# Cross-attention and top-2 mixture-of-experts layer, pipelined over eight batches

A Trainium2 kernel in raw Bass, and a series of changes to it. Each change is traced through the code, then its result is given.

Eight batches pass through a software pipeline: each call of `step(p, a, b, c, d)` works on up to five consecutive batches at different stages, in 16 slots on the tensor, scalar and vector engines. The tensor engine first computes scores for the row maximum (`max_scores`, read by `reduce_max` on the vector engine), then transposed scores with the negated maximum added as extra contraction rows (`scores`, read by `exps` on the scalar engine). Queries and keys are split into bf16 parts that travel through DRAM scratch, with transfers issued by the sync engine in `write_scratch`, `read_stacks` and `max_rows`. Attention output feeds a residual, a top-2 router and eight experts whose results `add_experts` accumulates and `finish` adds to `x_all`. All ordering between engines comes from hand-counted semaphores, with values such as `count(a, UNITS, v)` equal to 16 times the batch number plus an offset.

## The inputs

The reference program's inputs, by name, type and shape:

~~~text
x: float32 [8, 256, 128]
ctx_1024: float32 [8, 512, 128]
mask_BxSxS2_bf0: bool [8, 256, 512]
g_xattn: float32 [1]
g_ffn: float32 [1]
L0_xattn_W_Q: float32 [128, 128]
L0_xattn_W_K: float32 [128, 128]
L0_xattn_W_V: float32 [128, 128]
L0_xattn_W_O: float32 [128, 128]
L0_ffn_Wg: float32 [128, 8]
L0_ffn_W1: float32 [8, 128, 256]
L0_ffn_b1: float32 [8, 256]
L0_ffn_W2: float32 [8, 256, 128]
L0_ffn_b2: float32 [8, 128]
~~~

## The kernel

This version passes the check below. Parts that the changes do not touch are left out, as marked.

~~~python
from contextlib import ExitStack
import concourse.bass as bass
from concourse import mybir
F32 = mybir.dt.float32
BF16 = mybir.dt.bfloat16
U8 = mybir.dt.uint8
U32 = mybir.dt.uint32
I32 = mybir.dt.int32
ALU = mybir.AluOpType
ACT = mybir.ActivationFunctionType
AX_X = mybir.AxisListType.X
P = 128
B = 8
S = 256
S2 = 512
D = 128
H = 16
DK = D // H
QT = S // P
KC = S2 // P
PAIRS = H // 2
E = 8
HC = 2
VW = 32
UNITS = 2 * PAIRS
GROUPS = 4
SCALE = 1.0 / float(DK) ** 0.5
EPS = 1e-5
MASKED = -1e30
TWO_ONES = 1.0 + 0x3F80 * 2.0 ** -23
LOWEST = -1e29
Q_RUNS = [(0, 3, 1), (0, 2, 1), (0, 1, 1)]
K_RUNS = [(0, 1, 3), (1, 1, 2), (2, 1, 1)]
TERMS = 6
QK_ROWS = TERMS * DK
M_ROWS = 2
SCRATCH_DMAS = 2 * len(Q_RUNS)
STACK_DMAS = 2 * 2
MAX_DMAS = 2
HALF = PAIRS // 2
MX_UNITS = [(i, qt) for i in range(PAIRS) for qt in range(QT)]
HIDDEN_SLOTS = {11 + 2 * x: x for x in range(3)}
LATER_HIDDEN_SLOTS = {2 * x - 5: x for x in range(3, E)}
OUT_SLOTS = {14: 0}
LATER_OUT_SLOTS = {2 * x - 2: x for x in range(1, E)}
ADD_SLOTS = {4 * p + 1: p for p in range(E // 2)}
ROUTE_STEPS = 9
class Batch:
    def __init__(self, r, off):
        self.n = 2 * r + off
        self.turn = r + off // 2
        self.par = off % 2
        self.first = isinstance(self.n, int) and self.n == 0
        self.early = isinstance(self.n, int) and self.n < 2
    def tiles(self):
        return bass.ds(2 * self.n, QT)
def count(batch, per, k):
    return per * batch.n + k
def hold(engine, semaphore, value):
    engine.wait_ge(semaphore, value)
    engine.nop(nofuse=True)
def first_step(step):
    step(Batch(0, 0), None, None, None, None)
def later_steps(engine, step):
    def at(r, off):
        return tuple(Batch(r, off + k) if not isinstance(r, int) or 0 <= off + k < B else None for k in (2, 1, 0, -1, -2))
    for s in (-1, 0, 1):
        step(*at(0, s))
    with engine.Fori(0, 2) as r:
        step(*at(r, 2))
        step(*at(r, 3))
    for s in (6, 7, 8, 9):
        step(*at(0, s))
def build(nc, x, ctxT, mask, gates, wqT, wkT, wvT, woT, wg, w1, b1, w2, b2, eye, out):
    with ExitStack() as stack:
        def sb(name, shape, dt):
            return stack.enter_context(nc.sbuf_tensor(name, shape, dt))
        def sem(name):
            return stack.enter_context(nc.semaphore(name))
# ... lines 80 to 127 left out
        logit_d = sb("logit_d", [P, QT, E], F32)
        expert_e = sb("expert_e", [P, QT, E], F32)
        expert_sum = sb("expert_sum", [P, QT], F32)
        expert_inv = sb("expert_inv", [P, QT], F32)
        expert_p = sb("expert_p", [P, QT, E], F32)
        top_p = sb("top_p", [P, QT, 8], F32)
        top_i = sb("top_i", [P, QT, 8], U32)
        top_f = sb("top_f", [P, QT, 2], F32)
        is_top = sb("is_top", [P, 2, QT, E], F32)
        chosen = sb("chosen", [P, QT, E], F32)
        expert_no = sb("expert_no", [P, QT, E], F32)
        route_w = [sb(f"route_w{p}", [P, QT, E], F32) for p in range(2)]
        route_wT = sb("route_wT", [E, S], F32)
        any_col = sb("any_col", [P, 1], F32)
        any_row = sb("any_row", [1, 1], F32)
        any_flag = sb("any_flag", [1, 1], I32)
        bank = [stack.enter_context(nc.psum_tensor(f"bank{i}", [P, 512], F32)) for i in range(4, 8)]
        st_bank = stack.enter_context(nc.psum_tensor("st_bank", [P, 2, 512], F32))
        mx_bank = stack.enter_context(nc.psum_tensor("mx_bank", [P, 2, 512], F32))
        av_bank, h_bank, y_bank, misc = bank
        k_scratch = nc.dram_tensor("k_scratch", [2, 2, TERMS * DK, PAIRS, S2], BF16, kind="Internal").ap()
        q_scratch = nc.dram_tensor("q_scratch", [2, 2, TERMS * DK, PAIRS, S], BF16, kind="Internal").ap()
        max_scratch = nc.dram_tensor("max_scratch", [2, 2, M_ROWS * 2 * HALF, S], BF16, kind="Internal").ap()
        x_in = sem("x_in")
        x_rest_in = sem("x_rest_in")
        w_in = sem("w_in")
        mask_in = sem("mask_in")
        ffn_in = sem("ffn_in")
        batch_mask_in = [sem(f"batch_mask_in{p}") for p in range(2)]
# ... lines 157 to 227 left out
        def _(sp):
            x_tiles = x.rearrange("b (t p) d -> p (b t) d", p=P)
            mask_tiles = mask.rearrange("b (t p) k -> p (b t) k", p=P)
            def load_ctx(n):
                if not n.early:
                    hold(sp, v_mm, count(n, 1, -1))
                sp.dma_start(ctx_sb[n.par][:, :], ctxT[bass.ds(n.n, 1)].rearrange("b d k -> d (b k)")
                             ).then_inc(ctx_in[n.par], 16)
            def load_mask(n):
                if not n.early:
                    hold(sp, maskb_ready, count(n, 1, -1))
                sp.dma_start(mask_sb[n.par][:, :, :], mask_tiles[:, n.tiles(), :]).then_inc(batch_mask_in[n.par], 16)
# ... lines 240 to 247 left out
            def write_scratch(p):
                for parts, scratch, _, runs, high, low, written in jobs:
                    hold(sp, high, count(p, 1, 1))
                    hold(sp, low, count(p, 2, 2))
                    if not p.early:
                        hold(sp, stack_in[p.par][1], 16 * STACK_DMAS * p.turn)
                    for j in range(2):
                        t0 = 0
                        for part, n, copies in runs:
                            src = parts[64 * j:64 * j + 64, part:part + n, :]
                            if copies > 1:
                                src = src.to_broadcast([64, copies, parts.shape[2]])
                            t1 = t0 + n * copies
                            dst = scratch[p.par, j, t0 * DK:t1 * DK].rearrange("(t d) i n -> (d i) t n", d=DK)
                            sp.dma_start(dst, src).then_inc(written, 16)
                            t0 = t1
            def read_stacks(p, half):
                if p.early:
                    sp.wait_ge(stack_ones, 2)
                else:
                    hold(sp, st_mm, count(p, 2 * UNITS, -4 * UNITS + UNITS * (half + 1)))
                pairs = slice(half * HALF, (half + 1) * HALF)
                for _, scratch, rows, _, _, _, written in jobs:
                    hold(sp, written, count(p, 16 * SCRATCH_DMAS, 16 * SCRATCH_DMAS))
                    for j in range(2):
                        sp.dma_start(rows[p.par][64 * j:64 * j + QK_ROWS, pairs, :], scratch[p.par, j, :, pairs, :]
                                     ).then_inc(stack_in[p.par][half], 16)
            def max_rows(a, half):
                hold(sp, neg_maxT_ready, count(a, 2, half + 1))
                if not a.early:
                    hold(sp, neg_max_in[a.par][half], 16 * MAX_DMAS * a.turn)
                sp.dma_start(max_scratch[a.par, half], neg_maxT[:, :]).then_inc(max_scratch_out, 16)
                hold(sp, max_scratch_out, count(a, 32, 16 * (half + 1)))
                rows = max_scratch[a.par, half].rearrange("(m j i) n -> j m i n", j=2, i=HALF)
                for j in range(2):
                    r0 = 64 * j + QK_ROWS
                    sp.dma_start(q_stack[a.par][r0:r0 + M_ROWS, half * HALF:(half + 1) * HALF, :], rows[j]
                                 ).then_inc(neg_max_in[a.par][half], 16)
            def store(d):
                hold(sp, out_ready, count(d, 1, 1))
                sp.dma_start(out[bass.ds(d.n, 1)].rearrange("b (t p) d -> p (b t) d", p=P), x_all[:, d.tiles(), :]
                             ).then_inc(out_done, 16)
            def step(p, a, b, c, d):
                if p:
                    load_ctx(p)
                if b:
                    max_rows(b, 1)
                if a:
                    read_stacks(a, 1)
                if p:
                    load_mask(p)
                    write_scratch(p)
                if p:
                    read_stacks(p, 0)
                if a:
                    max_rows(a, 0)
                if d:
                    store(d)
            first_step(step)
            for dst, src in ((wo_sb[:, :], woT), (wg_sb[:, :], wg), (w1_sb[:, :, :], w1), (b1_sb[:, :, :], b1),
                             (w2_sb[:, :, :, :], w2), (b2_sb[:, :], b2)):
                sp.dma_start(dst, src).then_inc(ffn_in, 16)
            later_steps(sp, step)
            sp.wait_ge(out_done, 16 * B)
        @block.gpsimd
        def _(gp):
            gp.memset(minus_half[:, :], -0.5).then_inc(half_set, 1)
            gp.wait_ge(half_set, 1)
            def constants():
                for p in range(2):
                    gp.memset(k_stack[p][:, :, :].rearrange("p i n -> p (i n)").bitcast(F32), TWO_ONES
                              ).then_inc(stack_ones, 1)
                gp.wait_ge(w_in, 64)
                gp.tensor_copy(eye_b[:, :], eye_f[:, :]).then_inc(eye_b_set, 1)
                gp.iota(expert_no[:, :, :], pattern=[[0, QT], [1, E]], base=0, channel_multiplier=0,
                        allow_small_or_imprecise_dtypes=True).then_inc(numbers_set, 1)
            def low_parts(a, parts, rest, rest_ready, low_ready, written):
                gp.wait_ge(rest_ready, count(a, 1, 1))
                if not a.first:
                    hold(gp, written, count(a, 16 * SCRATCH_DMAS, 0))
                gp.tensor_scalar(parts[:, 1, :], rest[:, :], 1.0, 1.0, ALU.mult, ALU.mult).then_inc(low_ready, 1)
                gp.wait_ge(low_ready, count(a, 2, 1))
                gp.tensor_tensor(parts[:, 2, :], rest[:, :], parts[:, 1, :], ALU.subtract).then_inc(low_ready, 1)
            def rstd(n, step_sem, dst, ready):
                hold(gp, step_sem, count(n, 5, 5))
                gp.tensor_tensor(dst[:, :], var_eps[:, :], minus_half[:, :], ALU.pow).then_inc(ready, 1)
            def mask_bias(a):
                if not a.early:
                    gp.wait_ge(st_mm, count(a, 2 * UNITS, -2 * UNITS))
                hold(gp, batch_mask_in[a.par], 16 * (a.turn + 1))
                gp.tensor_scalar(maskb[a.par][:, :, :], mask_sb[a.par][:, :, :], MASKED, 1.0, ALU.mult, ALU.mult
                                 ).then_inc(maskb_ready, 1)
# ... lines 340 to 355 left out
        def _(pe):
            def transpose_x(p, b):
                pe.wait_ge(xn_ready, count(p, 1, 1))
                if p.first:
                    pe.wait_ge(w_in, 64)
                if b:
                    pe.wait_ge(neg_maxT_ready, count(b, 2, 2))
                for t in range(QT):
                    mm = pe.transpose(misc[:, t * P:(t + 1) * P], xn[:, t, :], eye_f[:, :])
                mm.then_inc(xnT_mm, 1)
            def project_q(p):
                pe.wait_ge(xnT_ready, count(p, 1, 1))
                pe.matmul(misc[:, 0:S], wq_sb[:, :], xnT[:, :], start=True, stop=True).then_inc(q_mm, 1)
            def project_k(p, c):
                pe.wait_ge(ctx_in[p.par], 16 * (p.turn + 1))
                pe.wait_ge(q_rest_ready, count(p, 1, 1))
                if c:
                    pe.wait_ge(att_n_ready, count(c, 2, 2))
                pe.matmul(misc[:, :], wk_sb[:, :], ctx_sb[p.par][:, :], start=True, stop=True).then_inc(k_mm, 1)
            def project_v(a, p, c):
                if c:
                    pe.wait_ge(att_nT_ready, count(c, 1, 1))
                elif p:
                    pe.wait_ge(k_rest_ready, count(p, 1, 1))
                for ch in range(KC):
                    mm = pe.matmul(misc[:, ch * P:(ch + 1) * P], ctx_sb[a.par][:, ch * P:(ch + 1) * P], wv_sb[:, :],
                                   start=True, stop=True)
                mm.then_inc(v_mm, 1)
            def max_scores(a, v, masked, spare):
                i, qt = MX_UNITS[v]
                if v % (UNITS // 2) == 0:
                    pe.wait_ge(stack_in[a.par][v // (UNITS // 2)], 16 * STACK_DMAS * (a.turn + 1))
                if v == 0:
                    if masked:
                        pe.wait_ge(eye_b_set, 1)
                        pe.wait_ge(maskb_ready, count(a, 1, 1))
                target = st_bank if spare and v % 2 else mx_bank
                if spare:
                    if v >= 2:
                        pe.wait_ge(mx_read, count(a, UNITS, v - 1))
                else:
                    pe.wait_ge(mx_read, count(a, UNITS, v))
                for j in range(2):
                    r0 = 64 * j
                    mm = pe.matmul(target[:, j, :], q_stack[a.par][r0:r0 + QK_ROWS, i, qt * P:(qt + 1) * P],
                                   k_stack[a.par][r0:r0 + QK_ROWS, i, :], start=True, stop=not masked)
                if masked:
                    for j in range(2):
                        mm = pe.matmul(target[:, j, :], eye_b[:, :], maskb[a.par][:, qt, :], start=False, stop=True)
                mm.then_inc(mx_mm, 1)
            def transpose_max(n, half, c, d):
                pe.wait_ge(neg_max_step, count(n, 6, 3 * (half + 1)))
                if half == 0:
                    pe.wait_ge(eye_b_set, 1)
                    if c:
                        pe.wait_ge(x2_ready, count(c, 1, 1))
                    else:
                        pe.wait_ge(v_ready, count(n, 1, 1))
                elif d:
                    pe.wait_ge(acc_set, count(d, 1, 1))
                elif c:
                    pe.wait_ge(att_n_ready, count(c, 2, 1))
                out_t = misc[:, :].bitcast(BF16)
                for t in range(QT):
                    mm = pe.transpose(out_t[0:M_ROWS * 2 * HALF, t * P:(t + 1) * P],
                                      neg_max_parts[:, t, :, :].rearrange("p m h -> p (m h)"), eye_b[:, :])
                mm.then_inc(neg_max_mm, 1)
            def scores(b, u, masked):
                i, half = divmod(u, 2)
                if u % (UNITS // 2) == 0:
                    pe.wait_ge(neg_max_in[b.par][u // (UNITS // 2)], 16 * MAX_DMAS * (b.turn + 1))
                if b.first and u == 0:
                    pe.wait_ge(mx_read, UNITS)
                else:
                    pe.wait_ge(probs_ready, count(b, 2 * UNITS, 2 * u))
                for cc in range(2):
                    for j in range(2):
                        r0, ch = 64 * j, 2 * half + cc
                        rows = QK_ROWS + M_ROWS
                        mm = pe.matmul(st_bank[:, j, cc * S:(cc + 1) * S],
                                       k_stack[b.par][r0:r0 + rows, i, ch * P:(ch + 1) * P],
                                       q_stack[b.par][r0:r0 + rows, i, :], start=True, stop=True, skip_group_check=masked)
                        if masked:
                            for t in range(QT):
                                mm = pe.matmul(st_bank[:, j, cc * S + t * P:cc * S + (t + 1) * P],
                                               maskb[b.par][:, t, ch * P:(ch + 1) * P], eye_b[:, :],
                                               start=False, stop=True, skip_group_check=True)
                        if cc == 1:
                            mm.then_inc(st_mm, 1)
            def values(b, g, ch):
                if ch == 0:
                    pe.wait_ge(probs_ready, count(b, 2 * UNITS, 8 * (g + 1)))
                    if g == 0:
                        pe.wait_ge(v_ready, count(b, 1, 1))
                    if g % 2 == 0 and not (b.first and g == 0):
                        pe.wait_ge(att_ready, count(b, 2, g // 2))
                for jj in range(4):
                    unit = 2 * (jj // 2) + ch // 2
                    cc = ch % 2
                    mm = pe.matmul(av_bank[VW * jj:VW * (jj + 1), (g % 2) * S:(g % 2 + 1) * S],
                                   v_sb[b.par][:, ch, 4 * g + jj, :],
                                   probs[:, g % 2, unit, jj % 2, cc * S:(cc + 1) * S],
                                   start=(ch == 0), stop=(ch == KC - 1), skip_group_check=True)
                if ch == KC - 1:
                    mm.then_inc(av_mm, 1)
# ... lines 461 to 479 left out
            def transpose_normed(c, p):
                pe.wait_ge(att_n_ready, count(c, 2, 2))
                if p:
                    pe.wait_ge(k_rest_ready, count(p, 1, 1))
                for t in range(QT):
                    mm = pe.transpose(misc[:, t * P:(t + 1) * P], att_n[:, t, :], eye_f[:, :])
                mm.then_inc(att_nT_mm, 1)
            def project_out(c, a):
                pe.wait_ge(att_nT_ready, count(c, 1, 1))
                if c.first:
                    pe.wait_ge(ffn_in, 16 * 7)
                if a:
                    pe.wait_ge(v_ready, count(a, 1, 1))
                for t in range(QT):
                    mm = pe.matmul(misc[:, t * P:(t + 1) * P], att_nT[:, t * P:(t + 1) * P], wo_sb[:, :],
                                   start=True, stop=True)
                mm.then_inc(proj_mm, 1)
            def transpose_x2(c, a):
                pe.wait_ge(xn2_ready, count(c, 1, 1))
                if a:
                    pe.wait_ge(neg_maxT_ready, count(a, 2, 1))
                for t in range(QT):
                    mm = pe.transpose(misc[:, t * P:(t + 1) * P], xn2[:, t, :], eye_f[:, :])
                mm.then_inc(xn2T_mm, 1)
            def gate(c):
                pe.wait_ge(xn2T_ready, count(c, 1, 1))
                for t in range(QT):
                    mm = pe.matmul(misc[:, t * E:(t + 1) * E], xn2T[c.par][:, t * P:(t + 1) * P], wg_sb[:, :],
                                   start=True, stop=True)
                mm.then_inc(logits_mm, 1)
            def transpose_route(c, b):
                pe.wait_ge(route_ready, count(c, 1, 1))
                if b:
                    pe.wait_ge(att_n_ready, count(b, 2, 1))
                for t in range(QT):
                    mm = pe.transpose(misc[0:E, t * P:(t + 1) * P], route_w[c.par][:, t, :], eye_f[:, :])
                mm.then_inc(routeT_mm, 1)
            def bias2(c):
                pe.wait_ge(routeT_ready, count(c, 1, 1))
                for t in range(QT):
                    mm = pe.matmul(misc[:, t * P:(t + 1) * P], route_wT[:, t * P:(t + 1) * P], b2_sb[:, :],
                                   start=True, stop=True)
                mm.then_inc(b2_mm, 1)
            def hidden(n, x_, spare):
                if x_ == 0:
                    pe.wait_ge(xn2T_ready, count(n, 1, 1))
                if spare:
                    bank_x = mx_bank[:, x_ % 2, :]
                    pe.wait_ge(mx_read, B * UNITS)
                    pe.wait_ge(h_ready, count(n, 2 * E, 2 * x_ - 2))
                else:
                    bank_x = h_bank[:, :]
                    if not (n.first and x_ == 0):
                        pe.wait_ge(h_ready, count(n, 2 * E, 2 * x_))
                for ch in range(HC):
                    mm = pe.matmul(bank_x[:, ch * S:(ch + 1) * S], w1_sb[:, x_, ch * P:(ch + 1) * P],
                                   xn2T[n.par][:, :], start=True, stop=True)
                mm.then_inc(h_mm, 1)
            def expert_out(n, x_):
                pe.wait_ge(h_ready, count(n, 2 * E, 2 * x_ + 2))
                el = x_ % 2
                if el == 0 and not (n.first and x_ == 0):
                    pe.wait_ge(acc_step, count(n, 2 * E, 2 * x_))
                for t in range(QT):
                    k = 2 * el + t
                    for ch in range(HC):
                        mm = pe.matmul(y_bank[:, k * P:(k + 1) * P], h_sb[:, x_ % 4, ch, t * P:(t + 1) * P],
                                       w2_sb[:, x_, ch, :], start=(ch == 0), stop=(ch == HC - 1))
                mm.then_inc(y_mm, 1)
            def step_of(masked):
                def step(p, a, b, c, d):
                    for slot in range(UNITS):
                        if b:
                            scores(b, slot, masked)
                        if a:
                            max_scores(a, slot, masked, spare=not b)
                        if slot < 4 and c:
                            values(c, 3, slot)
                        if slot >= 4 and b:
                            values(b, slot // 4 - 1, slot % 4)
                        if c and slot in HIDDEN_SLOTS:
                            hidden(c, HIDDEN_SLOTS[slot], spare=not a)
                        if d and slot in LATER_HIDDEN_SLOTS:
                            hidden(d, LATER_HIDDEN_SLOTS[slot], spare=not a)
                        if c and slot in OUT_SLOTS:
                            expert_out(c, OUT_SLOTS[slot])
# ... lines 566 to 598 left out
            pe.wait_ge(k_rest_ready, 1)
            pe.transpose(misc[0:1, 0:P], any_col[:, :], eye_f[:, :]).then_inc(any_mm, 1)
            pe.wait_ge(any_flag_set, 1)
            any_masked = pe.value_load(any_flag[0:1, 0:1])
# ... lines 603 to 607 left out
        def _(act):
            act.wait_ge(ffn_in, 16)
            act.activation(gate_t[:, :], gates_sb[:, :], ACT.Tanh).then_inc(gates_set, 1)
            def copy_xnT(a):
                act.wait_ge(xnT_mm, count(a, 1, 1))
                act.copy(xnT[:, :], misc[:, 0:S]).then_inc(xnT_ready, 1)
            def high_part(a, mm, written, parts, width, ready):
                act.wait_ge(mm, count(a, 1, 1))
                if not a.first:
                    act.wait_ge(written, count(a, 16 * SCRATCH_DMAS, 0))
                act.copy(parts[:, 0, :], misc[:, 0:width]).then_inc(ready, 1)
            def copy_v(a):
                act.wait_ge(v_mm, count(a, 1, 1))
                if a.first:
                    act.wait_ge(v_filled, 4)
                if not a.early:
                    act.wait_ge(av_mm, count(a, 4, -4))
                act.copy(v_sb[a.par][:, :, :, 0:DK].rearrange("p c h d -> p (c h) d"),
                         misc[:, :].rearrange("p (c d) -> p c d", d=DK)).then_inc(v_ready, 1)
            def exps(b, u):
                g = u // 4
                for j in range(2):
                    act.wait_ge(st_mm, count(b, 2 * UNITS, 2 * u + j + 1))
                    if j == 0 and u % 4 == 0 and not (b.first and g < 2):
                        act.wait_ge(av_mm, count(b, 4, g - 1))
                    act.activation(probs[:, g % 2, u % 4, j, :], st_bank[:, j, :], ACT.Exp, scale=SCALE
                                   ).then_inc(probs_ready, 1)
            def copy_heads(b, hh):
                act.wait_ge(av_mm, count(b, 4, 2 * hh + 2))
                if not (b.first and hh == 0):
                    act.wait_ge(attT_mm, count(b, 2, hh))
                act.copy(att_sb[:, :, :].rearrange("p g s -> p (g s)"), av_bank[:, :]).then_inc(att_ready, 1)
            def copy_normed(c):
                act.wait_ge(att_nT_mm, count(c, 1, 1))
                act.copy(att_nT[:, :], misc[:, 0:S]).then_inc(att_nT_ready, 1)
            def copy_x2T(c):
                act.wait_ge(xn2T_mm, count(c, 1, 1))
                act.copy(xn2T[c.par][:, :], misc[:, 0:S]).then_inc(xn2T_ready, 1)
            def route_exp(c):
                act.wait_ge(logits_read, count(c, 1, 1))
                act.activation(expert_e[:, :, :], logit_d[:, :, :], ACT.Exp).then_inc(expert_e_ready, 1)
            def copy_routeT(c):
                act.wait_ge(routeT_mm, count(c, 1, 1))
                act.copy(route_wT[:, :], misc[0:E, 0:S]).then_inc(routeT_ready, 1)
            def set_acc(c):
                act.wait_ge(b2_mm, count(c, 1, 1))
                act.copy(acc[c.par][:, :, :].rearrange("p t d -> p (t d)"), misc[:, 0:S]).then_inc(acc_set, 1)
            def relu(n, x_, spare):
                bank_x = mx_bank[:, x_ % 2, :] if spare else h_bank[:, :]
                if not (n.first and x_ < 4):
                    act.wait_ge(y_mm, count(n, E, x_ - 3))
                act.wait_ge(h_mm, count(n, E, x_ + 1))
                for ch in range(HC):
                    act.activation(h_sb[:, x_ % 4, ch, :], bank_x[:, ch * S:(ch + 1) * S], ACT.Relu,
                                   bias=b1_sb[:, x_, ch:ch + 1]).then_inc(h_ready, 1)
            def step(p, a, b, c, d):
                for slot in range(UNITS):
                    if b:
                        exps(b, slot)
# ... lines 667 to 670 left out
                    if c and slot in HIDDEN_SLOTS:
                        relu(c, HIDDEN_SLOTS[slot], spare=not a)
                    if d and slot in LATER_HIDDEN_SLOTS:
                        relu(d, LATER_HIDDEN_SLOTS[slot], spare=not a)
                    if p and slot == 1:
                        copy_xnT(p)
# ... lines 677 to 696 left out
        def _(dve):
            def statistics(n, step_sem):
                for t in range(QT):
                    dve.bn_stats(ln_stats[:, t, :], x_all[:, bass.ds(2 * n.n + t, 1), :].rearrange("p t d -> p (t d)")
                                 ).then_inc(step_sem, 1)
                hold(dve, step_sem, count(n, 5, 2))
                for t in range(QT):
                    dve.bn_aggr(ln_mv[:, t, :], ln_stats[:, t, :]).then_inc(step_sem, 1)
                dve.wait_ge(step_sem, count(n, 5, 4))
                dve.tensor_scalar(var_eps[:, :], ln_mv[:, :, 1], EPS, None, ALU.add).then_inc(step_sem, 1)
            def layernorm(n, rstd_ready, rstd, dst, dst_free, ready):
                dve.wait_ge(rstd_ready, count(n, 1, 1))
                if not n.first:
                    dve.wait_ge(dst_free, count(n, 1, 0))
                for t in range(QT):
                    ln = dve.tensor_scalar(dst[:, t, :], x_all[:, bass.ds(2 * n.n + t, 1), :].rearrange("p t d -> p (t d)"),
                                           ln_mv[:, t, 0:1], rstd[:, t:t + 1], ALU.subtract, ALU.mult)
                ln.then_inc(ready, 1)
            def rest(a, high, parts, dst, width, low, ready):
                dve.wait_ge(high, count(a, 1, 1))
                if not a.first:
                    dve.wait_ge(low, count(a, 2, 0))
                dve.tensor_tensor(dst[:, :], misc[:, 0:width], parts[:, 0, :], ALU.subtract).then_inc(ready, 1)
            def reduce_max(a, v, spare):
                i, qt = MX_UNITS[v]
                source = st_bank if spare and v % 2 else mx_bank
                dve.wait_ge(mx_mm, count(a, UNITS, v + 1))
                dve.tensor_reduce(row_max[:, qt, :, i], source[:, :, :], AX_X, ALU.max).then_inc(mx_read, 1)
            def negate_max(a, half):
                dve.wait_ge(mx_read, count(a, UNITS, UNITS // 2 * (half + 1)))
                pairs = slice(half * HALF, (half + 1) * HALF)
                dve.tensor_scalar(neg_max[:, :, :, :], row_max[:, :, :, pairs], LOWEST, -1.0, ALU.max, ALU.mult
                                  ).then_inc(neg_max_step, 1)
                dve.wait_ge(neg_max_step, count(a, 6, 3 * half + 1))
                if not (a.first and half == 0):
                    dve.wait_ge(neg_max_mm, count(a, 2, half))
                src = neg_max[:, :, :, :].rearrange("p t j i -> p t (j i)")
                dve.tensor_copy(neg_max_parts[:, :, 0, :], src).then_inc(neg_max_step, 1)
                dve.wait_ge(neg_max_step, count(a, 6, 3 * half + 2))
                dve.tensor_tensor(neg_max_parts[:, :, 1, :], src, neg_max_parts[:, :, 0, :], ALU.subtract
                                  ).then_inc(neg_max_step, 1)
            def copy_maxT(n, half):
                dve.wait_ge(neg_max_mm, count(n, 2, half + 1))
                if not (n.first and half == 0):
                    dve.wait_ge(max_scratch_out, count(n, 32, 16 * half))
                dve.tensor_copy(neg_maxT[:, :], misc[:, :].bitcast(BF16)[0:M_ROWS * 2 * HALF, 0:S]
                                ).then_inc(neg_maxT_ready, 1)
            def normalise(b, hh):
                dve.wait_ge(attT_mm, count(b, 2, hh + 1))
                heads = misc[:, :].rearrange("p (k w) -> p k w", w=VW)
                dve.tensor_scalar(den[:, :], heads[:, :, DK], 1e-30, None, ALU.max).then_inc(den_step, 1)
                dve.wait_ge(den_step, count(b, 4, 2 * hh + 1))
                dve.reciprocal(rden[:, :], den[:, :]).then_inc(den_step, 1)
                dve.wait_ge(den_step, count(b, 4, 2 * hh + 2))
                if hh == 0 and not b.first:
                    dve.wait_ge(att_nT_mm, count(b, 1, 0))
                half = H // 2
                dve.tensor_tensor(
                    att_n[:, :, hh * 64:(hh + 1) * 64].rearrange("p t (h d) -> p t h d", d=DK),
                    misc[:, :].rearrange("p (t h w) -> p t h w", t=QT, h=half)[:, :, :, 0:DK],
                    rden[:, :].rearrange("p (t h) -> p t h", t=QT).unsqueeze(3).to_broadcast([P, QT, half, DK]),
                    ALU.mult).then_inc(att_n_ready, 1)
            def residual(c):
                dve.wait_ge(proj_mm, count(c, 1, 1))
                if c.first:
                    dve.wait_ge(gates_set, 1)
                xt = x_all[:, c.tiles(), :]
                dve.scalar_tensor_tensor(out=xt, in0=misc[:, 0:S].rearrange("p (t d) -> p t d", t=QT),
                                         scalar=gate_t[:, 0:1], in1=xt, op0=ALU.mult, op1=ALU.add).then_inc(x2_ready, 1)
                hold(dve, x2_ready, count(c, 1, 1))
            def logits(c):
                hold(dve, logits_mm, count(c, 1, 1))
                lg = misc[:, 0:QT * E].rearrange("p (t e) -> p t e", t=QT)
                for t in range(QT):
                    dve.max(logit_top[:, t, :], lg[:, t, :]).then_inc(logits_step, 1)
                dve.wait_ge(logits_step, count(c, 2, 2))
                dve.tensor_tensor(logit_d[:, :, :], lg, logit_top[:, :, 0:1].to_broadcast([P, QT, E]), ALU.subtract
                                  ).then_inc(logits_read, 1)
            def routed(c, k, ins):
                ins.then_inc(route_step, 1)
                return count(c, ROUTE_STEPS, k)
            def route_softmax(c):
                dve.wait_ge(expert_e_ready, count(c, 1, 1))
                done = routed(c, 1, dve.tensor_reduce(expert_sum[:, :], expert_e[:, :, :], AX_X, ALU.add))
                dve.wait_ge(route_step, done)
                done = routed(c, 2, dve.reciprocal(expert_inv[:, :], expert_sum[:, :]))
                dve.wait_ge(route_step, done)
                done = routed(c, 3, dve.tensor_tensor(
                    expert_p[:, :, :], expert_e[:, :, :],
                    expert_inv[:, :].unsqueeze(2).to_broadcast([P, QT, E]), ALU.mult))
                hold(dve, route_step, done)
                for t in range(QT):
                    top = dve.max(top_p[:, t, :], expert_p[:, t, :])
                done = routed(c, 4, top)
                hold(dve, route_step, done)
                for t in range(QT):
                    top = dve.max_index(top_i[:, t, :], top_p[:, t, :], expert_p[:, t, :])
                routed(c, 5, top)
            def route_choose(c):
                dve.wait_ge(route_step, count(c, ROUTE_STEPS, 5))
                done = routed(c, 6, dve.tensor_copy(top_f[:, :, :], top_i[:, :, 0:2]))
                dve.wait_ge(route_step, done)
                for m in range(2):
                    done = routed(c, 7 + m, dve.tensor_tensor(
                        is_top[:, m, :, :], expert_no[:, :, :],
                        top_f[:, :, m:m + 1].to_broadcast([P, QT, E]), ALU.is_equal))
                dve.wait_ge(route_step, done)
                done = routed(c, 9, dve.tensor_tensor(chosen[:, :, :], is_top[:, 0, :, :], is_top[:, 1, :, :], ALU.add))
                dve.wait_ge(route_step, done)
                dve.tensor_tensor(route_w[c.par][:, :, :], chosen[:, :, :], expert_p[:, :, :], ALU.mult
                                  ).then_inc(route_ready, 1)
            def add_experts(c, p):
                dve.wait_ge(y_mm, count(c, E, 2 * p + 2))
                for el in range(2):
                    x_ = 2 * p + el
                    if x_ == 0:
                        dve.wait_ge(acc_set, count(c, 1, 1))
                        dve.wait_ge(route_ready, count(c, 1, 1))
                    else:
                        dve.wait_ge(acc_step, count(c, 2 * E, 2 * x_))
                    for t in range(QT):
                        k = 2 * el + t
                        dve.scalar_tensor_tensor(out=acc[c.par][:, t, :], in0=y_bank[:, k * P:(k + 1) * P],
                                                 scalar=route_w[c.par][:, t, x_:x_ + 1], in1=acc[c.par][:, t, :],
                                                 op0=ALU.mult, op1=ALU.add).then_inc(acc_step, 1)
            def finish(d):
                dve.wait_ge(acc_step, count(d, 2 * E, 2 * E))
                xt = x_all[:, d.tiles(), :]
                dve.scalar_tensor_tensor(out=xt, in0=acc[d.par][:, :, :], scalar=gate_t[:, 1:2], in1=xt,
                                         op0=ALU.mult, op1=ALU.add).then_inc(out_ready, 1)
            def step(p, a, b, c, d):
                for slot in range(UNITS):
                    if p and slot == 0:
                        statistics(p, ln1_step)
                    if p and slot == 1:
                        layernorm(p, rstd1_ready, rstd1, xn, xnT_mm, xn_ready)
                    if p and p.first and slot == 1:
                        for q in range(2):
                            dve.memset(v_sb[q][:, :, :, :], 0.0).then_inc(v_filled, 1)
                        dve.wait_ge(v_filled, 2)
                        for q in range(2):
                            dve.memset(v_sb[q][:, :, :, DK:DK + 1], 1.0).then_inc(v_filled, 1)
                    if a:
                        reduce_max(a, slot, spare=not b)
                    if b and slot == 0:
                        copy_maxT(b, 1)
                    if d and slot in ADD_SLOTS:
                        add_experts(d, ADD_SLOTS[slot])
                    if p and slot == 3:
                        rest(p, q1_ready, q_parts, q_rest, S, q_low_ready, q_rest_ready)
                    if c and slot == 4:
                        normalise(c, 1)
                    if p and slot == 5:
# ... lines 850 to 855 left out
                    if a and slot == 9:
                        copy_maxT(a, 0)
                    if c and slot == 9:
                        layernorm(c, rstd2_ready, rstd2, xn2, xn2T_mm, xn2_ready)
                    if c and slot == 11:
                        logits(c)
                    if b and slot == 12:
                        normalise(b, 0)
                    if c and slot == 12:
                        route_softmax(c)
                    if c and slot == 13:
                        route_choose(c)
                    if d and slot == 14:
                        finish(d)
                    if a and slot == 15:
                        negate_max(a, 1)
            dve.wait_ge(x_in, 16)
            first_step(step)
            dve.wait_ge(mask_in, 16)
            dve.tensor_reduce(any_col[:, :], mask_all[:, :, :].rearrange("p t k -> p (t k)").bitcast(I32), AX_X, ALU.max
                              ).then_inc(any_col_set, 1)
            dve.wait_ge(any_mm, 1)
            dve.tensor_reduce(any_row[:, :], misc[0:1, 0:P], AX_X, ALU.max).then_inc(any_row_set, 1)
            dve.wait_ge(any_row_set, 1)
            dve.tensor_scalar(any_flag[:, :], any_row[:, :], 1.0, None, ALU.min).then_inc(any_flag_set, 1)
# ... lines 881 to 883 left out
def kernel(x, ctx_1024, mask_BxSxS2_bf0, g_xattn, g_ffn, L0_xattn_W_Q, L0_xattn_W_K, L0_xattn_W_V, L0_xattn_W_O,
# ... lines 885 to 888 left out
    def pair_order(w):
        return np.ascontiguousarray(np.asarray(w).T.reshape(D, PAIRS, 2, DK).transpose(0, 2, 3, 1).reshape(D, D))
# ... lines 891 to 908 left out
    args = {name: nc.dram_tensor(f"in_{name}", a.shape, mybir.dt.from_np(a.dtype), kind="ExternalInput").ap()
            for name, a in arrays.items()}
    result = nc.dram_tensor("out_0", (B, S, D), F32, kind="ExternalOutput").ap()
# ... lines 912 to 915 left out
~~~

## The check

Each version is built for the chip and then run in the instruction-level simulator with its race detector on. The run must end, and the outputs must be finite and agree with the reference within bounds. A version can fail by a data race (a PSUM bank conflict among them), a semaphore race, a deadlock, NaN or inf, wrong values, a read of memory that it has not written, or a refusal by the build. The simulator fills memory that was never written with NaN and refuses most reads of bytes that still belong to an earlier tile.

## Change 1, to the kernel above

~~~diff
--- before.py
+++ after.py
@@ -141,10 +141,12 @@
         any_col = sb("any_col", [P, 1], F32)
         any_row = sb("any_row", [1, 1], F32)
         any_flag = sb("any_flag", [1, 1], I32)
-        bank = [stack.enter_context(nc.psum_tensor(f"bank{i}", [P, 512], F32)) for i in range(4, 8)]
+        bank = [stack.enter_context(nc.psum_tensor(f"bank{i}", [P, 512], F32)) for i in (4, 7)]
         st_bank = stack.enter_context(nc.psum_tensor("st_bank", [P, 2, 512], F32))
         mx_bank = stack.enter_context(nc.psum_tensor("mx_bank", [P, 2, 512], F32))
-        av_bank, h_bank, y_bank, misc = bank
+        ffn_bank = stack.enter_context(nc.psum_tensor("ffn_bank", [P, 2, 512], F32))
+        av_bank, misc = bank
+        h_bank, y_bank = ffn_bank[:, 0, :], ffn_bank[:, 1, :]
         k_scratch = nc.dram_tensor("k_scratch", [2, 2, TERMS * DK, PAIRS, S2], BF16, kind="Internal").ap()
         q_scratch = nc.dram_tensor("q_scratch", [2, 2, TERMS * DK, PAIRS, S], BF16, kind="Internal").ap()
         max_scratch = nc.dram_tensor("max_scratch", [2, 2, M_ROWS * 2 * HALF, S], BF16, kind="Internal").ap()
@@ -389,9 +391,9 @@
                     if masked:
                         pe.wait_ge(eye_b_set, 1)
                         pe.wait_ge(maskb_ready, count(a, 1, 1))
-                target = st_bank if spare and v % 2 else mx_bank
+                target = ffn_bank if spare and v % 2 else mx_bank
                 if spare:
-                    if v >= 2:
+                    if not (a.first and v < 2):
                         pe.wait_ge(mx_read, count(a, UNITS, v - 1))
                 else:
                     pe.wait_ge(mx_read, count(a, UNITS, v))
@@ -424,9 +426,7 @@
                 i, half = divmod(u, 2)
                 if u % (UNITS // 2) == 0:
                     pe.wait_ge(neg_max_in[b.par][u // (UNITS // 2)], 16 * MAX_DMAS * (b.turn + 1))
-                if b.first and u == 0:
-                    pe.wait_ge(mx_read, UNITS)
-                else:
+                if not (b.first and u == 0):
                     pe.wait_ge(probs_ready, count(b, 2 * UNITS, 2 * u))
                 for cc in range(2):
                     for j in range(2):
@@ -528,7 +528,7 @@
                     pe.wait_ge(mx_read, B * UNITS)
                     pe.wait_ge(h_ready, count(n, 2 * E, 2 * x_ - 2))
                 else:
-                    bank_x = h_bank[:, :]
+                    bank_x = h_bank
                     if not (n.first and x_ == 0):
                         pe.wait_ge(h_ready, count(n, 2 * E, 2 * x_))
                 for ch in range(HC):
@@ -552,7 +552,7 @@
                         if b:
                             scores(b, slot, masked)
                         if a:
-                            max_scores(a, slot, masked, spare=not b)
+                            max_scores(a, slot, masked, spare=not c)
                         if slot < 4 and c:
                             values(c, 3, slot)
                         if slot >= 4 and b:
@@ -719,7 +719,7 @@
                 dve.tensor_tensor(dst[:, :], misc[:, 0:width], parts[:, 0, :], ALU.subtract).then_inc(ready, 1)
             def reduce_max(a, v, spare):
                 i, qt = MX_UNITS[v]
-                source = st_bank if spare and v % 2 else mx_bank
+                source = ffn_bank if spare and v % 2 else mx_bank
                 dve.wait_ge(mx_mm, count(a, UNITS, v + 1))
                 dve.tensor_reduce(row_max[:, qt, :, i], source[:, :, :], AX_X, ALU.max).then_inc(mx_read, 1)
             def negate_max(a, half):
@@ -837,7 +837,7 @@
                         for q in range(2):
                             dve.memset(v_sb[q][:, :, :, DK:DK + 1], 1.0).then_inc(v_filled, 1)
                     if a:
-                        reduce_max(a, slot, spare=not b)
+                        reduce_max(a, slot, spare=not c)
                     if b and slot == 0:
                         copy_maxT(b, 1)
                     if d and slot in ADD_SLOTS:
~~~

The change joins the banks of `h_bank` and `y_bank` into `ffn_bank`, lets `max_scores` and `reduce_max` alternate into it while `c` is absent, and edits the `mx_read` waits. Two things are to be checked: whether every `ffn_bank` score is read before `max_scores` or `hidden` overwrites it, and whether the first `scores` needs no `mx_read` wait to write `st_bank`.

`c` is absent while `a` is batch 0 and while `a` is batch 1. In both steps `max_scores` and `reduce_max` receive the same `spare=not c`, so even units use `mx_bank` and odd units `ffn_bank` on both engines. Each `reduce_max` adds one to `mx_read`. The wait `count(a, UNITS, v - 1)` is 16n + v - 1, which covers the unit two back, the last user of the same bank: batch 1 waits for 15 before unit 0 (unit 14 read) and for 16 before unit 1 (unit 15 read). Only units 0 and 1 of batch 0 skip it, and no earlier scores exist there.

Batch 2 runs with `c` present and waits for 32 + v. `hidden` first writes at slot 11 and `expert_out` at slot 14 of that step, behind unit 11's wait for 43, so all 32 earlier reads are done.

`max_scores` now names only `ffn_bank` and `mx_bank`. `scores` writes `st_bank` and `exps` reads it, so at batch 0, `u` = 0, no unread score lies there. Every later call waits for `probs_ready` at 32n + 2u, which means the previous unit's exponentials have been read out.

Verdict: it passes the check.

Result: the version passed the check.

## Change 2, on top of change 1

~~~diff
--- before.py
+++ after.py
@@ -426,7 +426,9 @@
                 i, half = divmod(u, 2)
                 if u % (UNITS // 2) == 0:
                     pe.wait_ge(neg_max_in[b.par][u // (UNITS // 2)], 16 * MAX_DMAS * (b.turn + 1))
-                if not (b.first and u == 0):
+                if b.first and u == 0:
+                    pe.wait_ge(mx_read, UNITS)
+                else:
                     pe.wait_ge(probs_ready, count(b, 2 * UNITS, 2 * u))
                 for cc in range(2):
                     for j in range(2):
@@ -528,7 +530,7 @@
                     pe.wait_ge(mx_read, B * UNITS)
                     pe.wait_ge(h_ready, count(n, 2 * E, 2 * x_ - 2))
                 else:
-                    bank_x = h_bank
+                    bank_x = h_bank[:, :]
                     if not (n.first and x_ == 0):
                         pe.wait_ge(h_ready, count(n, 2 * E, 2 * x_))
                 for ch in range(HC):
@@ -653,7 +655,7 @@
                 act.wait_ge(b2_mm, count(c, 1, 1))
                 act.copy(acc[c.par][:, :, :].rearrange("p t d -> p (t d)"), misc[:, 0:S]).then_inc(acc_set, 1)
             def relu(n, x_, spare):
-                bank_x = mx_bank[:, x_ % 2, :] if spare else h_bank[:, :]
+                bank_x = mx_bank[:, x_ % 2, :] if spare else h_bank
                 if not (n.first and x_ < 4):
                     act.wait_ge(y_mm, count(n, E, x_ - 3))
                 act.wait_ge(h_mm, count(n, E, x_ + 1))
~~~

The change restores the `mx_read` wait before the first `scores` and swaps the spelling of the `h_bank` view in `hidden` and `relu`. Two things are to be checked: whether `mx_read` reaches `UNITS` without work queued behind that wait on the tensor engine, and whether `h_bank[:, :]` in `hidden` and `h_bank` in `relu` name the same columns of `ffn_bank`.

The restored wait sits in `scores` for batch 0, `u` = 0, the first call of slot 0 in the step with `a` = batch 1. All 16 `max_scores` of batch 0 were issued in the step before, units 2 to 15 needing `mx_read` of only v - 1 and units 0 and 1 not waiting for it. Just ahead, the same call waits for `neg_max_in[b.par][0]` at 32; that comes from `max_rows(a, 0)`, which holds for `copy_maxT(a, 0)` at vector slot 9. Past that slot, the remaining `reduce_max` calls for units 10 to 15 need `mx_mm` up to 16, all from matmuls already queued ahead. So `mx_read` reaches 16 with nothing behind the wait needed.

In the version it starts from, `h_bank` is `ffn_bank[:, 0, :]`, a view of 128 partitions by 512 columns. `h_bank[:, :]` takes all of both dimensions, so it is the same region. `hidden` writes `bank_x[:, ch * S:(ch + 1) * S]`, columns 0 to 255 and 256 to 511, and `relu` reads the same two ranges after `h_mm` reaches 8n + x_ + 1. Writer and reader name the same columns.

Verdict: it passes the check.

Result: the version passed the check.

## Change 3, to the kernel above

~~~diff
--- before.py
+++ after.py
@@ -297,12 +297,12 @@
                 if p:
                     load_mask(p)
                     write_scratch(p)
+                if d:
+                    store(d)
                 if p:
                     read_stacks(p, 0)
                 if a:
                     max_rows(a, 0)
-                if d:
-                    store(d)
             first_step(step)
             for dst, src in ((wo_sb[:, :], woT), (wg_sb[:, :], wg), (w1_sb[:, :, :], w1), (b1_sb[:, :, :], b1),
                              (w2_sb[:, :, :, :], w2), (b2_sb[:, :], b2)):
@@ -772,37 +772,30 @@
                 dve.wait_ge(logits_step, count(c, 2, 2))
                 dve.tensor_tensor(logit_d[:, :, :], lg, logit_top[:, :, 0:1].to_broadcast([P, QT, E]), ALU.subtract
                                   ).then_inc(logits_read, 1)
-            def routed(c, k, ins):
-                ins.then_inc(route_step, 1)
-                return count(c, ROUTE_STEPS, k)
-            def route_softmax(c):
+            def route(c):
+                k = [0]
+                def link(ins, need=True):
+                    k[0] += 1
+                    ins.then_inc(route_step, 1)
+                    if need:
+                        hold(dve, route_step, count(c, ROUTE_STEPS, k[0]))
                 dve.wait_ge(expert_e_ready, count(c, 1, 1))
-                done = routed(c, 1, dve.tensor_reduce(expert_sum[:, :], expert_e[:, :, :], AX_X, ALU.add))
-                dve.wait_ge(route_step, done)
-                done = routed(c, 2, dve.reciprocal(expert_inv[:, :], expert_sum[:, :]))
-                dve.wait_ge(route_step, done)
-                done = routed(c, 3, dve.tensor_tensor(
-                    expert_p[:, :, :], expert_e[:, :, :],
-                    expert_inv[:, :].unsqueeze(2).to_broadcast([P, QT, E]), ALU.mult))
-                hold(dve, route_step, done)
+                link(dve.tensor_reduce(expert_sum[:, :], expert_e[:, :, :], AX_X, ALU.add))
+                link(dve.reciprocal(expert_inv[:, :], expert_sum[:, :]))
+                link(dve.tensor_tensor(expert_p[:, :, :], expert_e[:, :, :],
+                                       expert_inv[:, :].unsqueeze(2).to_broadcast([P, QT, E]), ALU.mult))
                 for t in range(QT):
                     top = dve.max(top_p[:, t, :], expert_p[:, t, :])
-                done = routed(c, 4, top)
-                hold(dve, route_step, done)
+                link(top)
                 for t in range(QT):
                     top = dve.max_index(top_i[:, t, :], top_p[:, t, :], expert_p[:, t, :])
-                routed(c, 5, top)
-            def route_choose(c):
-                dve.wait_ge(route_step, count(c, ROUTE_STEPS, 5))
-                done = routed(c, 6, dve.tensor_copy(top_f[:, :, :], top_i[:, :, 0:2]))
-                dve.wait_ge(route_step, done)
+                link(top)
+                link(dve.tensor_copy(top_f[:, :, :], top_i[:, :, 0:2]))
                 for m in range(2):
-                    done = routed(c, 7 + m, dve.tensor_tensor(
-                        is_top[:, m, :, :], expert_no[:, :, :],
-                        top_f[:, :, m:m + 1].to_broadcast([P, QT, E]), ALU.is_equal))
-                dve.wait_ge(route_step, done)
-                done = routed(c, 9, dve.tensor_tensor(chosen[:, :, :], is_top[:, 0, :, :], is_top[:, 1, :, :], ALU.add))
-                dve.wait_ge(route_step, done)
+                    link(dve.tensor_tensor(is_top[:, m, :, :], expert_no[:, :, :],
+                                           top_f[:, :, m:m + 1].to_broadcast([P, QT, E]), ALU.is_equal), m == 1)
+                link(dve.tensor_tensor(chosen[:, :, :], is_top[:, 0, :, :], is_top[:, 1, :, :], ALU.add))
+                assert k[0] == ROUTE_STEPS
                 dve.tensor_tensor(route_w[c.par][:, :, :], chosen[:, :, :], expert_p[:, :, :], ALU.mult
                                   ).then_inc(route_ready, 1)
             def add_experts(c, p):
@@ -862,10 +855,8 @@
                     if b and slot == 12:
                         normalise(b, 0)
                     if c and slot == 12:
-                        route_softmax(c)
-                    if c and slot == 13:
-                        route_choose(c)
-                    if d and slot == 14:
+                        route(c)
+                    if d and slot == 13:
                         finish(d)
                     if a and slot == 15:
                         negate_max(a, 1)
~~~

The change moves `store` ahead of `read_stacks(p, 0)` and `max_rows(a, 0)`, merges the two routing functions into `route` at slot 12, and runs `finish` at slot 13. Two things are to be checked: whether `out_ready` can arrive without any transfer now queued behind `store`, and whether each `route_step` wait in `route` matches the increments and covers the operands read next.

`store(d)` holds for `out_ready`, which `finish(d)` adds at slot 13, after `add_experts(d, 3)` in the same slot body. That needs `y_mm` for expert 7, put at slot 12 by `LATER_OUT_SLOTS`. Until then `scores` and `max_scores` need `neg_max_in[b.par]` and `stack_in[a.par]`: half 0 was issued a step earlier, half 1 by `max_rows(b, 1)` and `read_stacks(a, 1)` ahead of `store`. The transfers now behind it serve `max_scores` on `p`, `scores` on `a` and the half-1 `copy_maxT`, all in the next step. No circle forms.

Each `link` adds one to `route_step` and, except at the first compare, holds for 9n + k: sum, reciprocal, product, max, index, copy, two compares and an add make 9, matching the assertion. Each hold precedes the instruction that reads the result. The first of each `t` pair, and the first compare, has a second Vector instruction and a hold behind it; the Trainium skill, "VectorE: DVE Perf Modes", names either as removing a stale read. `route_w[c.par]` is written before `add_experts(d, 3)`, which reads the other buffer, `route_w[d.par]`.

Verdict: it passes the check.

Result: the version passed the check.

## Change 4, to the kernel above

~~~diff
--- before.py
+++ after.py
@@ -141,10 +141,12 @@
         any_col = sb("any_col", [P, 1], F32)
         any_row = sb("any_row", [1, 1], F32)
         any_flag = sb("any_flag", [1, 1], I32)
-        bank = [stack.enter_context(nc.psum_tensor(f"bank{i}", [P, 512], F32)) for i in range(4, 8)]
+        bank = [stack.enter_context(nc.psum_tensor(f"bank{i}", [P, 512], F32)) for i in (4, 7)]
         st_bank = stack.enter_context(nc.psum_tensor("st_bank", [P, 2, 512], F32))
         mx_bank = stack.enter_context(nc.psum_tensor("mx_bank", [P, 2, 512], F32))
-        av_bank, h_bank, y_bank, misc = bank
+        ffn_bank = stack.enter_context(nc.psum_tensor("ffn_bank", [P, 2, 512], F32))
+        av_bank, misc = bank
+        h_bank, y_bank = ffn_bank[:, 0, :], ffn_bank[:, 1, :]
         k_scratch = nc.dram_tensor("k_scratch", [2, 2, TERMS * DK, PAIRS, S2], BF16, kind="Internal").ap()
         q_scratch = nc.dram_tensor("q_scratch", [2, 2, TERMS * DK, PAIRS, S], BF16, kind="Internal").ap()
         max_scratch = nc.dram_tensor("max_scratch", [2, 2, M_ROWS * 2 * HALF, S], BF16, kind="Internal").ap()
~~~

The change replaces the separate `h_bank` and `y_bank` tensors with two views of one two-bank tensor, `ffn_bank`, and leaves all their uses alone. Two things are to be checked: whether slicing the views again in `hidden`, `relu`, `expert_out` and `add_experts` yields the intended columns, and whether the PSUM tensors fit the eight banks with `h_bank` and `y_bank` in different ones.

`h_bank` is `ffn_bank[:, 0, :]` and `y_bank` is `ffn_bank[:, 1, :]`, each 128 partitions by 512 fp32 columns, the shape the separate tensors had. `hidden` and `relu` slice `h_bank[:, :]` again into columns 0 to 255 and 256 to 511. `expert_out` and `add_experts` use `y_bank[:, k * P:(k + 1) * P]` for k from 0 to 3, columns 0 to 511. Every slice stays inside its view, and the writer and the reader of each use the same range.

The PSUM tensors are two of one bank, `bank4` and `bank7`, and `st_bank`, `mx_bank` and `ffn_bank` at 2 × 512 fp32, two banks each: 2 + 6 = 8, all the banks there are. Every tensor is a whole number of 2 KiB banks, so index 0 and index 1 of `ffn_bank` fall in different banks. That separation matters, because `hidden` waits on `h_ready` and not on the `add_experts` reads of `y_bank`. Reuse of `h_bank` stays guarded by `h_ready` and reuse of `y_bank` by `acc_step`, with unchanged counts.

Verdict: it passes the check.

Result: the version passed the check.

## Change 5, on top of change 2

~~~diff
--- before.py
+++ after.py
@@ -426,9 +426,7 @@
                 i, half = divmod(u, 2)
                 if u % (UNITS // 2) == 0:
                     pe.wait_ge(neg_max_in[b.par][u // (UNITS // 2)], 16 * MAX_DMAS * (b.turn + 1))
-                if b.first and u == 0:
-                    pe.wait_ge(mx_read, UNITS)
-                else:
+                if not (b.first and u == 0):
                     pe.wait_ge(probs_ready, count(b, 2 * UNITS, 2 * u))
                 for cc in range(2):
                     for j in range(2):
~~~

The change removes the `mx_read` wait before the first `scores`, leaving that call with only its `neg_max_in` wait. Two things are to be checked: whether no unread result of `max_scores` lies in `st_bank` when the first `scores` writes it, and whether the next batch's `max_scores` still waits for the reads of `mx_bank` and `ffn_bank` through its own `mx_read` waits.

In the version it starts from, `max_scores` picks `target = ffn_bank if spare and v % 2 else mx_bank`, and `reduce_max` picks from the same pair. `st_bank` is written by `scores` and read by `exps`. Ahead of the first `scores` on the tensor queue stand batch 0's 16 `max_scores`, none of which wrote `st_bank`. The call's own operands, the negated-maximum rows of `q_stack`, are covered by `neg_max_in` at 16 * 2 * 1 = 32. The removed wait protected nothing in the bank being written.

Behind that call comes unit 0 of batch 1, into `mx_bank`. `a.first` is false there, so `if not (a.first and v < 2):` keeps the wait: 16 + 0 - 1 = 15, which includes unit 14, the last `mx_bank` read of batch 0. Unit 1 waits for 16, which includes unit 15, the last `ffn_bank` read. Unit v waits for 15 + v, covering unit v - 2 of its own batch. Batch 2 has `c` present and waits for 32 + v, so every earlier read is complete before either bank is written again.

Verdict: it passes the check.

Result: the version passed the check.

## Change 6, to the kernel above

~~~diff
--- before.py
+++ after.py
@@ -552,7 +552,7 @@
                         if b:
                             scores(b, slot, masked)
                         if a:
-                            max_scores(a, slot, masked, spare=not b)
+                            max_scores(a, slot, masked, spare=not c)
                         if slot < 4 and c:
                             values(c, 3, slot)
                         if slot >= 4 and b:
~~~

The change makes the tensor engine pass `spare=not c` instead of `spare=not b` to `max_scores`. Two things are to be checked: whether `reduce_max` reads the bank that `max_scores` wrote in every step, and whether `st_bank` is free of live `scores` results whenever `max_scores` targets it.

Take the step with `a` = batch 1, `b` = batch 0 and `c` absent. `max_scores` gets `spare=not c`, which is true, and sends odd units to `st_bank`. `reduce_max` still gets `spare=not b`, which is false, and reads `mx_bank` for every unit. The two disagree on all eight odd units: the maximum for unit 1 is taken over unit 0's scores.

In slot 1, `scores(b, 1)` waits for `probs_ready` at 2, fills both halves of `st_bank` and raises `st_mm` to 3 and 4. `exps(b, 1)` with j = 0 waits for 3 and reads `st_bank[:, 0, :]`. Next on the tensor queue is `max_scores(a, 1)`: `if v >= 2:` skips its only `mx_read` wait, and it has no `probs_ready` wait. Its `start=True` matmul writes `st_bank[:, 0, :]` with nothing ordering it against that activation.

The bank mismatch also leaves unit 2's write of `mx_bank` (wait 17) unordered with unit 1's read (the 18th). That write stands behind `scores(b, 2)`, which waits for `probs_ready` at 4, so the `st_bank` conflict is met first.

Verdict: it fails with a data race.

Result: the version failed with a data race.

~~~text
PsumBankConflict: PSUM bank conflict (core 0): Activation READ(st_bank) and the earlier PE WRITE(st_bank) both use PSUM bank 4, partitions 0-31, and nothing orders them: the earlier instruction is PE instruction #60 and engine Activation is only synchronized with PE instructions through #58. Two engines may not access one 2048-byte PSUM bank within the same 32-partition quadrant at the same time, reads included and whether or not their bytes overlap (here partitions 0-127 on PE and 0-127 on Activation): the bank is one single-ported RAM per partition and the hardware does not arbitrate. On trn2 the NEFF runs to completion and NRT reports TRAINIUM_NC_ERROR_TYPE_PSUM_COLLISION (NRT_EXEC_COMPLETED_WITH_ERR, code 1004), a colliding read can return corrupted data and a colliding Activation or DVE write is mostly dropped; measured for every pairing of a PE write, an Activation read or write and a DVE read or write in one block, clean across quadrants and across banks. Order the two with a semaphore wait, or put them on different banks. (neuron-cc's scheduler fences such pairs, in a pass concourse does not run; Tile serializes the accesses to each PSUM bank.)
[cut]
~~~

## Change 7, on top of change 1

This one passes the check and is taken as given; a later change starts from it.

~~~diff
--- before.py
+++ after.py
@@ -653,7 +653,7 @@
                 act.wait_ge(b2_mm, count(c, 1, 1))
                 act.copy(acc[c.par][:, :, :].rearrange("p t d -> p (t d)"), misc[:, 0:S]).then_inc(acc_set, 1)
             def relu(n, x_, spare):
-                bank_x = mx_bank[:, x_ % 2, :] if spare else h_bank[:, :]
+                bank_x = mx_bank[:, x_ % 2, :] if spare else h_bank
                 if not (n.first and x_ < 4):
                     act.wait_ge(y_mm, count(n, E, x_ - 3))
                 act.wait_ge(h_mm, count(n, E, x_ + 1))
~~~

## Change 8, on top of change 7

~~~diff
--- before.py
+++ after.py
@@ -393,7 +393,7 @@
                         pe.wait_ge(maskb_ready, count(a, 1, 1))
                 target = ffn_bank if spare and v % 2 else mx_bank
                 if spare:
-                    if not (a.first and v < 2):
+                    if v >= 2:
                         pe.wait_ge(mx_read, count(a, UNITS, v - 1))
                 else:
                     pe.wait_ge(mx_read, count(a, UNITS, v))
~~~

The change drops the `mx_read` wait for units 0 and 1 of every batch whose `max_scores` runs with `spare` set, not only the first. Two things are to be checked: whether the previous batch's last `mx_bank` read is complete before unit 0 writes, and whether its last `ffn_bank` read is complete before unit 1 writes.

Batch 0's last even unit is 14, read from `mx_bank` by the vector engine once `mx_mm` reaches 15. The tensor engine's last `mx_read` wait for batch 0 is in unit 15: 15 - 1 = 14, which covers units 0 to 13. In the next step `scores(b, 0)` has no `mx_read` wait in the version it starts from. Its `neg_max_in[b.par][0]` wait leads back through `max_rows(a, 0)` to `copy_maxT(a, 0)` at vector slot 9, so to unit 9 only.

Then unit 0 of batch 1 reaches `max_scores` with `spare` set, and `if v >= 2:` skips the wait. What it does wait for, `stack_in[a.par][0]` at 64, comes from `read_stacks(p, 0)`, which for an early batch waits on `stack_ones` and the scratch writes, not on any maximum. The matmul writes `mx_bank` while nothing orders it after unit 14's reduction: a tensor write and a vector read on one bank.

Unit 1 skips its wait for unit 15's `ffn_bank` read in the same way, but `transpose_max(b, 1)` stands ahead of it on the tensor queue and waits for `neg_max_step` at 6, which `negate_max` raises only after that read, so `mx_bank` is where the ordering breaks.

Verdict: it fails with a data race.

Result: the version failed with a data race.

~~~text
PsumBankConflict: PSUM bank conflict (core 0): PE WRITE(mx_bank) and the earlier DVE READ(mx_bank) both use PSUM bank 4, partitions 0-31, and nothing orders them: the earlier instruction is DVE instruction #44 and engine PE is only synchronized with DVE instructions through #43. Two engines may not access one 2048-byte PSUM bank within the same 32-partition quadrant at the same time, reads included and whether or not their bytes overlap (here partitions 0-127 on DVE and 0-127 on PE): the bank is one single-ported RAM per partition and the hardware does not arbitrate. On trn2 the NEFF runs to completion and NRT reports TRAINIUM_NC_ERROR_TYPE_PSUM_COLLISION (NRT_EXEC_COMPLETED_WITH_ERR, code 1004), a colliding read can return corrupted data and a colliding Activation or DVE write is mostly dropped; measured for every pairing of a PE write, an Activation read or write and a DVE read or write in one block, clean across quadrants and across banks. Order the two with a semaphore wait, or put them on different banks. (neuron-cc's scheduler fences such pairs, in a pass concourse does not run; Tile serializes the accesses to each PSUM bank.)
[cut]
~~~

## Change 9, to the kernel above

~~~diff
--- before.py
+++ after.py
@@ -837,7 +837,7 @@
                         for q in range(2):
                             dve.memset(v_sb[q][:, :, :, DK:DK + 1], 1.0).then_inc(v_filled, 1)
                     if a:
-                        reduce_max(a, slot, spare=not b)
+                        reduce_max(a, slot, spare=not c)
                     if b and slot == 0:
                         copy_maxT(b, 1)
                     if d and slot in ADD_SLOTS:
~~~

The change makes the vector engine pass `spare=not c` instead of `spare=not b` to `reduce_max`. Two things are to be checked: whether `reduce_max` reads the bank that `max_scores` filled for every unit in every step, and whether any read of `st_bank` by `reduce_max` is ordered against `scores` writing there.

Take the step with `a` = batch 1, `b` = batch 0 and `c` absent. `max_scores` has `spare=not b`, false, so all 16 units go to `mx_bank`. `reduce_max` has `spare=not c`, true, so odd units read `st_bank`. The banks differ for eight units, and unit 1's maximum is taken over transposed scores of batch 0.

`reduce_max(a, 1)` waits only for `mx_mm` at 16 + 2 = 18. That matmul follows `scores(b, 1)` on the tensor queue, where matmuls complete in order, so this `scores` write is ordered before the read. The scalar engine's use is not: `scores(b, 1)` waited for `probs_ready` at 2, so only unit 0's two exponentials are known complete. `exps(b, 1)` with j = 0 reads `st_bank[:, 0, :]` after `st_mm` reaches 3, and no semaphore orders it with the vector read of the same bank. The Trainium skill, "PSUM — Partial Sum Buffer", counts a read against a read as a collision.

`scores(b, 2)` also rewrites `st_bank` without waiting for `mx_read`, but it waits for `probs_ready` at 4, so the conflict with unit 1's exponentials comes first.

Verdict: it fails with a data race.

Result: the version failed with a data race.

~~~text
PsumBankConflict: PSUM bank conflict (core 0): DVE READ(st_bank) and the earlier Activation READ(st_bank) both use PSUM bank 4, partitions 0-31, and nothing orders them: the earlier instruction is Activation instruction #11 and engine DVE is only synchronized with Activation instructions through #10. Two engines may not access one 2048-byte PSUM bank within the same 32-partition quadrant at the same time, reads included and whether or not their bytes overlap (here partitions 0-127 on Activation and 0-127 on DVE): the bank is one single-ported RAM per partition and the hardware does not arbitrate. On trn2 the NEFF runs to completion and NRT reports TRAINIUM_NC_ERROR_TYPE_PSUM_COLLISION (NRT_EXEC_COMPLETED_WITH_ERR, code 1004), a colliding read can return corrupted data and a colliding Activation or DVE write is mostly dropped; measured for every pairing of a PE write, an Activation read or write and a DVE read or write in one block, clean across quadrants and across banks. Order the two with a semaphore wait, or put them on different banks. (neuron-cc's scheduler fences such pairs, in a pass concourse does not run; Tile serializes the accesses to each PSUM bank.)
[cut]
~~~
